# A change to a kernel

A Trainium2 kernel in raw Bass. Each change is traced through the code before it is run; then its result is given, and at the end why.

## The inputs

The reference program's inputs, by name, type and shape:

~~~text
L0_attn_hidden_states: float32 [1, 2048, 128]
L0_attn_Wq: float32 [128, 128]
L0_attn_bq: float32 [128]
L0_attn_Wk: float32 [128, 128]
L0_attn_bk: float32 [128]
L0_attn_Wv: float32 [128, 128]
L0_attn_bv: float32 [128]
L0_attn_Wo: float32 [128, 128]
L0_attn_bo: float32 [128]
L0_attn_rel_W: float32 [3, 256]
L0_attn_rel_b: float32 [3]
L0_attn_logical_bias: float32 [16, 3]
L0_attn_gate_W: float32 [16, 128]
L0_attn_gate_b: float32 [16]
L0_ffn_Wr1: float32 [128, 64]
L0_ffn_br1: float32 [64]
L0_ffn_ln_scale: float32 [64]
L0_ffn_ln_bias: float32 [64]
L0_ffn_Wr2: float32 [64, 8]
L0_ffn_br2: float32 [8]
L0_ffn_W1: float32 [8, 128, 1024]
L0_ffn_b1: float32 [8, 1024]
L0_ffn_W2: float32 [8, 512, 128]
L0_ffn_b2: float32 [8, 128]
~~~

## The kernel

This version passes the check below. Parts that the changes do not touch are left out, as marked.

~~~python
from contextlib import ExitStack
import concourse.bass as bass
from concourse import mybir
F32 = mybir.dt.float32
F16 = mybir.dt.float16
BF16 = mybir.dt.bfloat16
ALU = mybir.AluOpType
ACT = mybir.ActivationFunctionType
AX_X = mybir.AxisListType.X
P = 128
S, D = 2048, 128
H, HD = 16, 8
T = S // P
PAIRS = H // 2
SLOTS = 6
QPART = [0, 0, 1, 0, 2, 1]
KPART = [0, 1, 0, 2, 0, 1]
ROWS = 2 * SLOTS * HD
SROWS = ROWS + 2 * 3
IB = 16
BLOCKS = P // IB
CHUNKS = 2
CW = S // CHUNKS
JC = CW // P
GROUPS, GH = 4, 3
GW = GH * HD + 1
VW = HD + 1
NS = 512
MAXS = S // NS * H
PER_KEY_TILE = 5
E, F = 8, 512
FT = F // P
R1 = 64
FC = S // NS
LN_EPS, ROUTER_EPS = 1e-5, 1e-6
WSCALE = 256.0
CONST = [("wqT", D), ("wkT", D), ("wvT", D), ("woT", D), ("relI", 3), ("relJ", 3), ("gateT", H),
# ... lines 38 to 44 left out
CW_ALL = n
def build(nc, x, consts, w1, w2, out):
    q_dram = nc.dram_tensor("q_parts", [2, SLOTS, HD * PAIRS, S], BF16, kind="Internal").ap()
    a_dram = nc.dram_tensor("a_parts", [S, 4, H], F16, kind="Internal").ap()
    ctx = ExitStack()
    with ctx:
        def sb(name, shape, dt, c=ctx):
            return c.enter_context(nc.sbuf_tensor(name, shape, dt))
        def sem(name, c=ctx):
            return c.enter_context(nc.semaphore(name))
        psS = ctx.enter_context(nc.psum_tensor("psS", [P, 2, 2 * NS], F32))
        psO = ctx.enter_context(nc.psum_tensor("psO", [P, NS], F32))
        psM = ctx.enter_context(nc.psum_tensor("psM", [P, 2, NS], F32))
        psX = ctx.enter_context(nc.psum_tensor("psX", [P, NS], F32))
        banks = [psS[:, 0, 0:NS], psS[:, 0, NS:], psS[:, 1, 0:NS], psS[:, 1, NS:],
                 psO[:, :], psM[:, 0, :], psM[:, 1, :], psX[:, :]]
        cst = sb("cst", [P, CW_ALL], F32)
        def C(name):
            return cst[:, AT[name]]
        xs = sb("xs", [P, T, D], F32)
# ... lines 65 to 71 left out
def rstd_of_variance(nc, dve, done, eps, g):
    rstd, var, newton = g["rstd"][:, :], g["var"][:, :], g["newton"][:, :]
    nc.vector.tensor_scalar(var, g["mv"][:, :, 1], eps, None, ALU.add).then_inc(done, 1)
    dve.wait_ge(done, 1)
    nc.vector.reciprocal(rstd, var).then_inc(done, 1)
    dve.wait_ge(done, 3)
    nc.vector.tensor_tensor(newton, rstd, rstd, ALU.mult).then_inc(done, 1)
    dve.wait_ge(done, 4)
    nc.vector.scalar_tensor_tensor(newton, newton, -0.5, var, ALU.mult, ALU.mult).then_inc(done, 1)
    dve.wait_ge(done, 5)
    nc.vector.scalar_tensor_tensor(rstd, newton, 1.5, rstd, ALU.add, ALU.mult).then_inc(done, 1)
    dve.wait_ge(done, 6)
def rstd_root(nc, act, done, g):
    act.wait_ge(done, 2)
    nc.scalar.activation(g["rstd"][:, :], g["rstd"][:, :], ACT.Sqrt).then_inc(done, 1)
def attention(nc, outer, sb, sem, g):
    C, xs, banks = g["C"], g["xs"], g["banks"]
    psS, psO, psM, psX = g["psS"], g["psO"], g["psM"], g["psX"]
    stats, mv, rstd, cst = g["stats"], g["mv"], g["rstd"], g["cst"]
    q_dram, a_dram = g["q_dram"], g["a_dram"]
    with ExitStack() as ctx:
        kst = sb("kst", [SROWS, PAIRS, S], BF16, ctx)
        V = sb("V", [P, T, GROUPS, GW], F32, ctx)
# ... lines 95 to 108 left out
def fetch_q(sp, g, t):
    for z in range(2):
        src = g["q_dram"][z, :, :, :].rearrange("n (d a) s -> (n d) a s", a=PAIRS)
        sp.dma_start(g["qnext"][z * SLOTS * HD:(z + 1) * SLOTS * HD, :, z, :],
                     src[:, :, bass.ds(t * P, P)]).then_inc(g["q_in"], 16)
def largest_logit(nc, g, t, c, r):
    top, b, a = g["top"][c][:, :], g["beta"][:, r, c * CW:(c + 1) * CW], g["alpha"][:, bass.ds(t, 1), r]
    if r == 1:
        return nc.vector.tensor_scalar(top, b, a, 0.0, ALU.add, ALU.max)
    return nc.vector.scalar_tensor_tensor(top, b, a, top, ALU.add, ALU.max)
def less_largest(nc, g, t, c, r):
    return nc.vector.scalar_tensor_tensor(g["rel"][c][r][:, :], g["beta"][:, r, c * CW:(c + 1) * CW],
                                          g["alpha"][:, bass.ds(t, 1), r], g["top"][c][:, :], ALU.add, ALU.subtract)
def prepare(nc, sb, sem, g):
    C, xs, banks, x = g["C"], g["xs"], g["banks"], g["x"]
# ... lines 124 to 127 left out
    with ExitStack() as ctx:
# ... lines 129 to 148 left out
        QSCALE = float(HD) ** -0.5
        with nc.Block() as block:
            @block.sync
            def _(sp):
                xv = x.rearrange("(t p) d -> p t d", p=P)
                for c in range(FC):
                    sp.dma_start(xs[:, 4 * c:4 * c + 4, :], xv[:, 4 * c:4 * c + 4, :]).then_inc(s[f"loadx{c}"], 16)
                sp.wait_ge(s["kone"], 1)
                sp.dma_start(kst[ROWS:SROWS, 1:PAIRS, :],
                             kst[ROWS:SROWS, 0:1, :].to_broadcast([SROWS - ROWS, PAIRS - 1, S])).then_inc(s["k_ones"], 16)
                for part in range(3):
                    sp.wait_ge(s["k_parts"], part + 1)
                    for n in range(SLOTS):
                        if KPART[n] == part:
                            for z in range(2):
                                sp.dma_start(kst[(z * SLOTS + n) * HD:(z * SLOTS + n + 1) * HD, :, :],
                                             parts[z * (P // 2):(z + 1) * (P // 2), 1, part, :]).then_inc(s["k_in"], 16)
                    sp.wait_ge(s["q_parts"], part + 1)
                    for n in range(SLOTS):
                        if QPART[n] == part:
                            sp.dma_start(q_dram[:, n, :, :], parts[:, 0, part, :]).then_inc(s["q_out"], 16)
                sp.wait_ge(s["a_parts"], 2)
                sp.dma_start(a_dram.rearrange("(t p) a h -> p t (a h)", p=P),
                             gparts[:, :, :, :].rearrange("p t a h -> p t (a h)")).then_inc(s["a_out"], 16)
                sp.wait_ge(s["q_out"], 16 * SLOTS)
                sp.wait_ge(s["zero_q"], 1)
                fetch_q(sp, g, 0)
                sp.wait_ge(s["k_in"], 16 * 2 * SLOTS)
                sp.wait_ge(s["k_ones"], 16)
                sp.wait_ge(s["a_out"], 16)
            @block.gpsimd
            def _(pool):
                nc.gpsimd.memset(kst[ROWS:SROWS, 0, :], 1.0).then_inc(s["kone"], 1)
                pool.wait_ge(s["kone"], 1)
                nc.gpsimd.memset(V[:, :, :, GW - 1:GW], 1.0).then_inc(s["v_ones"], 1)
                pool.wait_ge(s["v_ones"], 1)
                nc.gpsimd.memset(V1[:, :, :, HD:VW], 1.0).then_inc(s["v_ones"], 1)
                nc.gpsimd.memset(g["qnext"][:, :, :, :], 0.0).then_inc(s["zero_q"], 1)
                pool.wait_ge(s["q_parts"], 1)
                nc.gpsimd.tensor_tensor(rest[:, 0, :], proj[:, 0, :], parts[:, 0, 0, :],
                                        ALU.subtract).then_inc(s["q_rest"], 1)
                pool.wait_ge(s["q_parts"], 2)
                nc.gpsimd.tensor_tensor(parts[:, 0, 2, :], rest[:, 0, :], parts[:, 0, 1, :],
                                        ALU.subtract).then_inc(s["q_parts"], 1)
            @block.vector
            def _(dve):
# ... lines 195 to 202 left out
                L = C("bias").rearrange("p (r h) -> p r h", h=H)
# ... lines 204 to 283 left out
            def _(act):
                act.dma_start(cst[:, :], consts).then_inc(s["load"], 16)
                rstd_root(nc, act, s["rs"], g)
                for c in range(FC):
                    act.wait_ge(s["xt_ps"], c + 1)
                    nc.scalar.copy(xT[:, c * NS:(c + 1) * NS], banks[c]).then_inc(s["xt_ready"], 1)
                act.wait_ge(s["w_ready"], 14)
                for c in range(FC):
                    act.wait_ge(s["mm_q"], c + 1)
                    nc.scalar.activation(proj[:, 0, c * NS:(c + 1) * NS], banks[c], ACT.Identity,
                                         bias=bqs[:, 0:1], scale=QSCALE).then_inc(s["q_evac"], 1)
                act.wait_ge(s["q_evac"], FC)
                nc.scalar.copy(parts[:, 0, 0, :], proj[:, 0, :]).then_inc(s["q_parts"], 1)
                for r in range(2):
                    for c in range(FC):
                        n = r * FC + c
                        act.wait_ge(s["mm_b"], n + 1)
                        nc.scalar.copy(beta[:, r, c * NS:(c + 1) * NS], banks[1 + n % 3]).then_inc(s["b_copied"], 1)
                        if n == 2:
                            act.wait_ge(s["gsum"], 2)
                            nc.scalar.activation(gate[:, :, :], gate[:, :, :], ACT.Exp,
                                                 scale=-1.0).then_inc(s["gexp"], 1)
                        if n == 5:
                            act.wait_ge(s["q_rest"], 1)
                            nc.scalar.copy(parts[:, 0, 1, :], rest[:, 0, :]).then_inc(s["q_parts"], 1)
            @block.tensor
            def _(pe):
                pe.wait_ge(s["load"], 16)
                for t in range(T):
                    pe.wait_ge(s["xn_ready"], t + 1)
                    ins = nc.tensor.transpose(banks[t // 4][:, (t % 4) * P:(t % 4 + 1) * P], xn[:, t, :], C("ident"))
                    if t % 4 == 3:
                        ins.then_inc(s["xt_ps"], 1)
                pe.wait_ge(s["xt_ready"], FC)
                for w, mm, first in (("wkT", "mm_k", 4), ("wqT", "mm_q", 0)):
                    for c in range(FC):
                        nc.tensor.matmul(banks[first + c], C(w), xT[:, c * NS:(c + 1) * NS],
                                         start=True, stop=True).then_inc(s[mm], 1)
                pe.wait_ge(s["w_ready"], 13)
                pe.wait_ge(s["k_evac"], FC)
                for t in range(T):
                    ins = nc.tensor.matmul(banks[4][:, t * (2 + H):(t + 1) * (2 + H)], xT[:, t * P:(t + 1) * P],
                                           wnat[:, :], start=True, stop=True)
                ins.then_inc(s["mm_n"], 1)
                def project_v(c):
                    for t in range(4):
                        ins = nc.tensor.matmul(banks[(5, 6, 7, 4)[c]][:, t * P:(t + 1) * P],
                                               xT[:, (4 * c + t) * P:(4 * c + t + 1) * P], C("wvT"), start=True, stop=True)
                    ins.then_inc(s["mm_v"], 1)
                for c in range(3):
                    project_v(c)
                pe.wait_ge(s["q_evac"], FC)
                for r in range(2):
                    for c in range(FC):
                        n = r * FC + c
                        if n >= 3:
                            pe.wait_ge(s["b_copied"], n - 2)
                        if n == 3:
                            pe.wait_ge(s["gsum"], 2)
                            project_v(3)
                        nc.tensor.matmul(banks[1 + n % 3], dJb[:, r, :], xT[:, c * NS:(c + 1) * NS],
                                         start=True, stop=True).then_inc(s["mm_b"], 1)
def attend(nc, sb, sem, g):
    C, xs, stats, mv = g["C"], g["xs"], g["stats"], g["mv"]
    psS, psO, psM, psX = g["psS"], g["psO"], g["psM"], g["psX"]
# ... lines 349 to 351 left out
    with ExitStack() as ctx:
# ... lines 353 to 359 left out
        ET = sb("ET", [P, 2, H, P], F32, ctx)
# ... lines 361 to 376 left out
        def by_pair(ap):
            return ap.rearrange("p (n z) -> p z n", z=2)
        def wait(eng, name, per, tile, more):
            if isinstance(tile, int) and per * tile + more <= 0:
                return
            eng.wait_ge(s[name], tile * per + more)
        with nc.Block() as block:
            @block.sync
            def _(sp):
                def load_stack(t, c):
                    wait(sp, f"pd{c}", 2, t, 2)
                    wait(sp, "scores", 2 * T, t, -2 * T + 2 * JC * (c + 1))
                    for b in range(BLOCKS):
                        for z in range(2):
                            sp.dma_start(pst[z * (P // 2):(z + 1) * (P // 2), c, b, :],
                                         pp[b * IB:(b + 1) * IB, c, :, :]).then_inc(s[f"st_in{c}"], 16)
                def load_q(t):
                    wait(sp, "cur", 4, t, 0)
                    fetch_q(sp, g, t)
                def load_shift(t):
                    wait(sp, "shT", 1, t, 1)
                    for z in range(2):
                        sp.dma_start(qnext[ROWS + 3 * z:ROWS + 3 * z + 3, :, z, :],
                                     shT[z * 3 * PAIRS:(z + 1) * 3 * PAIRS, :]).then_inc(s["sh_in"], 16)
                def tile(t, last):
                    load_stack(t, 0)
                    load_shift(t)
                    if not last:
                        load_q(t + 1)
                    load_stack(t, 1)
                for n in range(8):
                    part = (n % 4) // 2 + 2 * (n // 4)
                    first = n // 4 * (P // 2)
                    src = g["a_dram"][:, part, :].rearrange("(b i) h -> i b h", i=IB)
                    sp.dma_start(ast[first + n % 4:first + P // 2:4, :, :], src).then_inc(a_in, 16)
                tile(0, False)
                with sp.Fori(1, T - 1) as t:
                    tile(t, False)
                tile(T - 1, True)
            @block.gpsimd
            def _(pool):
                nc.gpsimd.memset(sh[:, :], 0.0).then_inc(s["zero_sh"], 1)
                def total(t, c):
                    wait(pool, f"ex{c}", 3, t, 2)
                    wait(pool, f"rc{c}", 1, t, 0)
                    nc.gpsimd.tensor_tensor(tot[c][:, :], rel[c][0][:, :], rel[c][1][:, :], ALU.add).then_inc(s[f"sm{c}"], 1)
                    wait(pool, f"ex{c}", 3, t, 3)
                    wait(pool, f"sm{c}", 2, t, 1)
                    nc.gpsimd.tensor_tensor(tot[c][:, :], tot[c][:, :], low[c][:, :], ALU.add).then_inc(s[f"sm{c}"], 1)
                def check(t, c):
                    wait(pool, f"ln{c}", 2, t, 2)
                    nc.gpsimd.tensor_tensor(top[c][:, :], tot[c][:, :], low[c][:, :], ALU.mult).then_inc(s[f"nt{c}"], 1)
                def products(t, c):
                    wait(pool, f"rc{c}", 1, t, 1)
                    for l in rel[c]:
                        nc.gpsimd.tensor_tensor(l[:, :], l[:, :], top[c][:, :], ALU.mult).then_inc(s[f"pr{c}"], 1)
                def lows(t, c):
                    for r, l in enumerate(rel[c]):
                        wait(pool, f"hi{c}", 2, t, r + 1)
                        nc.gpsimd.tensor_tensor(pp[:, c, 2 * r + 1, :], l[:, :], pp[:, c, 2 * r, :],
                                                ALU.subtract).then_inc(s[f"pd{c}"], 1)
                def diagonal(t):
                    wait(pool, "cur", 4, t, 0)
                    nc.gpsimd.tensor_tensor(
                        anext[:, :, :],
                        ast[:, bass.ds(t * BLOCKS, BLOCKS), :].rearrange("p b (h a) -> p (b h) a", a=1)
                        .to_broadcast([P, BLOCKS * H, IB]),
                        diag[:, :].rearrange("p (a i) -> p a i", a=1).to_broadcast([P, BLOCKS * H, IB]),
                        ALU.mult).then_inc(s["anext"], 1)
                def ahead(t):
                    total(t, 0)
                    check(t, 0)
                    total(t, 1)
                    products(t, 0)
                    lows(t, 0)
                    check(t, 1)
                    products(t, 1)
                    lows(t, 1)
                ahead(0)
                pool.wait_ge(a_in, 16 * 8)
                diagonal(0)
                nc.gpsimd.tensor_tensor(xs[:, :, :], xs[:, :, :],
                                        C("bo").rearrange("p (a d) -> p a d", a=1).to_broadcast([P, T, D]),
                                        ALU.add).then_inc(s["bo"], 1)
                with pool.Fori(0, T - 1) as t:
                    diagonal(t + 1)
                    ahead(t + 1)
            @block.scalar
            def _(act):
                def exps(t, j, u):
                    wait(act, "scores", 2 * T, t, 2 * j + u + 1)
                    if u == 0:
                        wait(act, "av", T, t, j - 1)
                    nc.scalar.activation(
                        ET[:, j % 2, 8 * u:8 * u + 8, :].rearrange("p h (v i) -> p v h i", v=2),
                        psS[:, u, :].rearrange("p (v h i) -> p v h i", v=2, h=8),
                        ACT.Exp).then_inc(s["exps"], 1)
                def rel_exps(t, c, n):
                    dst, src, sc = ((rel[c][0], rel[c][0], 1.0), (rel[c][1], rel[c][1], 1.0), (low[c], top[c], -1.0))[n]
                    wait(act, f"lg{c}", 4, t, min(3 + n, 4))
                    if n == 2:
                        wait(act, f"rc{c}", 1, t, 0)
                    nc.scalar.activation(dst[:, :], src[:, :], ACT.Exp, scale=sc).then_inc(s[f"ex{c}"], 1)
                def rough_reciprocal(t, c, n):
                    if n == 0:
                        wait(act, f"sm{c}", 2, t, 2)
                        nc.scalar.activation(low[c][:, :], tot[c][:, :], ACT.Ln).then_inc(s[f"ln{c}"], 1)
                    else:
                        wait(act, f"ln{c}", 2, t, 1)
                        nc.scalar.activation(low[c][:, :], low[c][:, :], ACT.Exp, scale=-1.0).then_inc(s[f"ln{c}"], 1)
                def high(t, c, r):
                    wait(act, f"pr{c}", 2, t, r + 1)
                    wait(act, f"st_in{c}", 32 * BLOCKS, t, 0)
                    nc.scalar.copy(pp[:, c, 2 * r, :], rel[c][r][:, :]).then_inc(s[f"hi{c}"], 1)
                def copy_outputs(t):
                    wait(act, "av", T, t, T)
                    wait(act, "o_ps", 1, t, 0)
                    nc.scalar.copy(osb[:, :], psO[:, :]).then_inc(s["o_sb"], 1)
                def copy_transposed(t):
                    wait(act, "aT_ps", 1, t, 1)
                    nc.scalar.copy(attT[:, :], psX[:, 0:P]).then_inc(s["aT"], 1)
                beside = {(2, 0): (rel_exps, 0, 0), (3, 0): (rel_exps, 0, 1), (3, 1): (rel_exps, 0, 2),
# ... lines 499 to 502 left out
                          (12, 1): (high, 1, 0), (13, 0): (high, 1, 1)}
                def tile(t, first, last):
                    for j in range(T):
                        for u in range(2):
                            exps(t, j, u)
                            if not first and (j, u) == (1, 0):
                                copy_outputs(t - 1)
                            if not last and (j, u) in beside:
                                step, c, n = beside[j, u]
                                step(t + 1, c, n)
                        if not first and j == 5:
                            copy_transposed(t - 1)
# ... lines 515 to 530 left out
            def _(dve):
                nc.vector.memset(psO[:, :], 0.0).then_inc(s["zero_o"], 1)
                def logits_top(t, c, r):
                    if r == 1:
                        wait(dve, f"pr{c}", 2, t, 0)
                    else:
                        wait(dve, f"lg{c}", 4, t, 1)
                    largest_logit(nc, g, t, c, r).then_inc(s[f"lg{c}"], 1)
                def logits(t, c, r):
                    wait(dve, f"lg{c}", 4, t, 2)
                    wait(dve, f"pd{c}", 2, t, 0)
                    less_largest(nc, g, t, c, r).then_inc(s[f"lg{c}"], 1)
                def newton(t, c):
                    wait(dve, f"nt{c}", 1, t, 1)
                    nc.vector.scalar_tensor_tensor(top[c][:, :], top[c][:, :], -2.0, low[c][:, :], ALU.add,
                                                   ALU.mult).then_inc(s[f"rc{c}"], 1)
                def maxima(t, lo, hi):
                    for m in range(lo, hi):
                        wait(dve, "mxs", MAXS, t, m + 1)
                        h, c = divmod(m, S // NS)
                        nc.vector.reduce_max(mx[:, h, c:c + 1], psM[:, m % 2, :], AX_X).then_inc(s["mxused"], 1)
# ... lines 552 to 569 left out
                def shift_rows(t):
                    wait(dve, "shps", 1, t, 1)
                    wait(dve, "sh_in", 32, t, 0)
                    nc.vector.tensor_copy(shT[:, :], psX[0:2 * 3 * PAIRS, 0:P]).then_inc(s["shT"], 1)
                def to_current(t):
                    wait(dve, "q_in", 32, t, 32)
                    wait(dve, "sh_in", 32, t, 32)
                    wait(dve, "anext", 1, t, 1)
                    for u in range(2):
                        wait(dve, "scores", 2 * T, t, u - 1)
                        nc.vector.tensor_copy(qcur[:, 4 * u:4 * u + 4, :, :],
                                              qnext[:, 4 * u:4 * u + 4, :, :]).then_inc(s["cur"], 1)
                        ac, an = (m[:, :, :].rearrange("p (b h) i -> p b (h i)", h=H)[:, :, u * P:(u + 1) * P]
                                  for m in (acur, anext))
                        nc.vector.tensor_copy(ac, an).then_inc(s["cur"], 1)
# ... lines 585 to 598 left out
                def residual(t):
                    wait(dve, "y_ps", 1, t, 1)
                    dve.wait_ge(s["bo"], 1)
                    nc.vector.tensor_tensor(xs[:, bass.ds(t, 1), :], xs[:, bass.ds(t, 1), :],
                                            psX[:, P:2 * P].rearrange("p (a d) -> p a d", a=1),
                                            ALU.add).then_inc(s["y"], 1)
                    wait(dve, "y", 1, t, 1)
                    nc.vector.bn_stats(stats[:, bass.ds(t, 1), :].rearrange("p a n -> p (a n)"),
                                       xs[:, bass.ds(t, 1), :].rearrange("p a d -> p (a d)")).then_inc(s["st"], 1)
                beside = {(0, 0): ((logits_top, 0, 1), (logits_top, 0, 0), (logits, 0, 0)), (1, 4): ((logits, 0, 1),),
                          (2, 4): ((logits_top, 1, 1),), (4, 4): ((logits_top, 1, 0),), (5, 4): ((logits, 1, 0),),
                          (6, 4): ((logits, 1, 1),), (7, 4): ((newton, 0),), (11, 4): ((newton, 1),)}
                def tile(t, first, last):
                    for j in range(T):
                        if not last:
# ... lines 614 to 646 left out
            def _(pe):
                def scores(t, j, u, v):
# ... lines 649 to 666 left out
                    if v == 1:
                        ins.then_inc(s["scores"], 1)
                def times_v(t, j, half):
                    if half == 0:
                        wait(pe, "exps", 2 * T, t, 2 * j + 2)
# ... lines 672 to 680 left out
                    if half == 1:
                        ins.then_inc(s["av"], 1)
                def maxima(t, lo, hi):
                    for m in range(lo, hi):
                        h, c = divmod(m, S // NS)
                        wait(pe, "mxused", MAXS, t, m - 1)
                        nc.tensor.matmul(psM[:, m % 2, :], qnext[0:ROWS, h // 2, h % 2, :],
                                         kst[0:ROWS, h // 2, c * NS:(c + 1) * NS], start=True,
                                         stop=True).then_inc(s["mxs"], 1)
                def shift(t):
                    wait(pe, "sh", 6, t, 6)
                    wait(pe, "y", 1, t, -1)
                    nc.tensor.transpose(psX[:, 0:P], sh[:, :], C("ident")).then_inc(s["shps"], 1)
                def outputs(t):
                    wait(pe, "o_sb", 1, t, 1)
                    wait(pe, "shT", 1, t, 2)
                    for gr in range(4):
                        ins = nc.tensor.transpose(psX[:, gr * P:(gr + 1) * P], osb[:, gr * P:(gr + 1) * P], C("ident"))
                    ins.then_inc(s["o_ps"], 1)
                def out_transpose(t):
                    wait(pe, "att", GH + 1, t, GH + 1)
                    nc.tensor.transpose(psX[:, 0:P], att[:, :, :].rearrange("p h d -> p (h d)"),
                                        C("ident")).then_inc(s["aT_ps"], 1)
                def out_project(t):
                    wait(pe, "aT", 1, t, 1)
                    nc.tensor.matmul(psX[:, P:2 * P], attT[:, :], C("woT"), start=True, stop=True).then_inc(s["y_ps"], 1)
                def tile(t, first, last):
                    for j in range(T):
                        if j % JC == 0:
# ... lines 710 to 743 left out
                for gr in range(4):
                    ins = nc.tensor.transpose(psX[:, gr * P:(gr + 1) * P], osb[:, gr * P:(gr + 1) * P], C("ident"))
                ins.then_inc(s["o_ps"], 1)
                out_transpose(T - 1)
                out_project(T - 1)
def experts(nc, sb, sem, g):
    C, xs, banks = g["C"], g["xs"], g["banks"]
    stats, mv, rstd, cst = g["stats"], g["mv"], g["rstd"], g["cst"]
    w1, w2, out = g["w1"], g["w2"], g["out"]
    with ExitStack() as ctx:
# ... lines 754 to 763 left out
        wts = sb("wts", [P, T, E], F32, ctx)
        wtT = sb("wtT", [P, P], F32, ctx)
        b2own = sb("b2own", [P, T, D], F32, ctx)
        w1s = sb("w1s", [P, 2, 2 * F], F32, ctx)
        w1p = sb("w1p", [P, 2, 2, 2 * F], F16, ctx)
        xp = sb("xp", [P, 2, S], F16, ctx)
        wscale = sb("wscale", [P, 1], F32, ctx)
        down_wts = sb("down_wts", [P, T, E], F32, ctx)
        w2s = sb("w2s", [P, 2, FT, D], F32, ctx)
        G = sb("G", [P, 2, NS], F32, ctx)
        hid = sb("hid", [P, 2, FT, NS], F32, ctx)
        b1s = sb("b1s", [P, 2, 2 * FT], F32, ctx)
        b1_dram = g["consts"][:, AT["b1"]]
        names = ["dv", "wsc", "rs", "xn", "xt_ps", "xt", "h_ps", "h", "hst", "hrs", "hn", "gelu", "hT_ps", "hT",
                 "l_ps", "lg", "ex", "r", "w", "wT_ps", "wT", "own", "b2_ps", "x2",
                 "w_in0", "w_in1", "w_hi0", "w_hi1", "w_lo0", "w_lo1", "b1_sc0", "b1_sc1", "x_hi", "x_lo", "wd", "x2ps", "x1ps", "gl", "hd", "yps", "acc", "out"]
        s = {n: sem("e_" + n, ctx) for n in names}
        UP = FC * FT
        START = {"gl": 3, "hd": 3, "yps": 2, "acc": T}
        def wait(eng, name, per, e, more):
            eng.wait_ge(s[name], e * per + more + START.get(name, 0))
        with nc.Block() as block:
            @block.sync
            def _(sp):
                def load(e, buf):
                    if not isinstance(e, int):
                        wait(sp, "yps", FC, e, -FC)
                    sp.dma_start(w1s[:, buf, :], w1[bass.ds(e, 1), :, :].rearrange("a c f -> c (a f)")).then_inc(s[f"w_in{buf}"], 16)
                    sp.dma_start(w2s[:, buf, :, :],
                                 w2[bass.ds(e, 1), :, :].rearrange("a (n p) d -> p (a n) d", p=P)).then_inc(s[f"w_in{buf}"], 16)
                    sp.dma_start(b1s[:, buf, :], b1_dram[:, bass.ds(e * 2 * FT, 2 * FT)]).then_inc(s[f"w_in{buf}"], 16)
                load(0, 0)
                load(1, 1)
                with sp.Fori(1, E // 2) as p:
                    load(2 * p, 0)
                    load(2 * p + 1, 1)
                for c in range(FC):
                    wait(sp, "acc", T, E - 1, 4 * (c + 1))
                    sp.dma_start(out.rearrange("(t p) d -> p t d", p=P)[:, 4 * c:4 * c + 4, :],
                                 xs[:, 4 * c:4 * c + 4, :]).then_inc(s["out"], 16)
                sp.wait_ge(s["out"], 16 * FC)
            @block.gpsimd
            def _(pool):
                def split(e, buf, pair):
                    pool.wait_ge(s[f"w_in{buf}"], pair * 48 + 48)
                    if not isinstance(e, int):
                        wait(pool, "x1ps", UP, e, -UP)
                    by = wscale[:, :].to_broadcast([P, 2 * F])
                    nc.gpsimd.tensor_tensor(w1p[:, buf, 0, :], w1s[:, buf, :], by, ALU.mult).then_inc(s[f"w_hi{buf}"], 1)
                    nc.gpsimd.tensor_tensor(w1s[:, buf, :], w1s[:, buf, :], by, ALU.mult).then_inc(s[f"w_hi{buf}"], 1)
                    pool.wait_ge(s[f"w_hi{buf}"], pair * 2 + 2)
                    nc.gpsimd.tensor_tensor(w1p[:, buf, 1, :], w1s[:, buf, :], w1p[:, buf, 0, :],
                                            ALU.subtract).then_inc(s[f"w_lo{buf}"], 1)
                    nc.gpsimd.tensor_tensor(b1s[:, buf, 0:FT], b1s[:, buf, 0:FT],
                                            wscale[:, :].to_broadcast([P, FT]), ALU.mult).then_inc(s[f"b1_sc{buf}"], 1)
                nc.gpsimd.memset(wscale[:, :], WSCALE).then_inc(s["wsc"], 1)
                pool.wait_ge(s["wsc"], 1)
                nc.gpsimd.tensor_copy(wr2[:, :], C("wr2")).then_inc(s["own"], 1)
                nc.gpsimd.tensor_tensor(b2own[:, :, :], C("b2").rearrange("p (a d) -> p a d", a=1).to_broadcast([P, T, D]),
                                        C("own").rearrange("p (t a) -> p t a", a=1).to_broadcast([P, T, D]),
                                        ALU.mult).then_inc(s["own"], 1)
                split(0, 0, 0)
                for c in range(FC):
                    cols = slice(c * NS, (c + 1) * NS)
                    pool.wait_ge(s["x_hi"], c + 1)
                    nc.gpsimd.tensor_tensor(xp[:, 1, cols], xT[:, cols], xp[:, 0, cols],
                                            ALU.subtract).then_inc(s["x_lo"], 1)
                split(1, 1, 0)
                with pool.Fori(1, E // 2) as p:
                    split(2 * p, 0, p)
                    split(2 * p + 1, 1, p)
            @block.vector
            def _(dve):
# ... lines 837 to 843 left out
                for c in range(2):
                    dve.wait_ge(s["h_ps"], c + 1)
                    nc.vector.tensor_tensor(hr[:, 8 * c:8 * c + 8, :], banks[4 + c].rearrange("p (t n) -> p t n", n=R1),
                                            C("br1").rearrange("p (a n) -> p a n", a=1).to_broadcast([P, 8, R1]),
                                            ALU.add).then_inc(s["h"], 1)
                dve.wait_ge(s["h"], 2)
                dve.wait_ge(s["xn"], T)
# ... lines 851 to 864 left out
                nc.vector.tensor_tensor(hr[:, :, :], hr[:, :, :], C("lnb").rearrange("p (a n) -> p a n", a=1).to_broadcast([P, T, R1]),
                                        ALU.add).then_inc(s["hn"], 1)
                dve.wait_ge(s["l_ps"], 2)
                for z in range(2):
                    nc.vector.tensor_tensor(lgt[:, z:T:2, :], banks[6 + z][:, 0:T // 2 * E].rearrange("p (t e) -> p t e", e=E),
                                            C("br2").rearrange("p (a e) -> p a e", a=1).to_broadcast([P, T // 2, E]),
                                            ALU.add).then_inc(s["lg"], 1)
                dve.wait_ge(s["lg"], 2)
                nc.vector.reduce_max(row[:, :], lgt[:, :, :], AX_X).then_inc(s["r"], 1)
# ... lines 874 to 890 left out
                nc.vector.tensor_tensor(flat(same), flat(same), C("before").rearrange("p (a n) -> p a n", a=1).to_broadcast([P, T, E * E]),
                                        ALU.mult).then_inc(s["r"], 1)
                dve.wait_ge(s["r"], 8)
                nc.vector.tensor_tensor(flat(pairs), flat(pairs), flat(same), ALU.add).then_inc(s["r"], 1)
                dve.wait_ge(s["r"], 9)
                nc.vector.reduce_sum(wts[:, :, :], pairs[:, :, :, :], AX_X).then_inc(s["r"], 1)
                dve.wait_ge(s["r"], 10)
                nc.vector.tensor_scalar(wts[:, :, :], wts[:, :, :], 1.5, None, ALU.is_lt).then_inc(s["r"], 1)
                dve.wait_ge(s["r"], 11)
                nc.vector.tensor_tensor(wts[:, :, :], wts[:, :, :], lgt[:, :, :], ALU.mult).then_inc(s["r"], 1)
                dve.wait_ge(s["r"], 12)
                nc.vector.reduce_sum(row[:, :], wts[:, :, :], AX_X).then_inc(s["r"], 1)
                dve.wait_ge(s["r"], 13)
                nc.vector.reciprocal(row[:, :], row[:, :]).then_inc(s["r"], 1)
                dve.wait_ge(s["r"], 14)
                nc.vector.tensor_tensor(wts[:, :, :], wts[:, :, :], row[:, :].rearrange("p (t a) -> p t a", a=1).to_broadcast([P, T, E]),
                                        ALU.mult).then_inc(s["w"], 1)
                dve.wait_ge(s["w"], 1)
                nc.vector.tensor_scalar(down_wts[:, :, :], wts[:, :, :], 1.0 / WSCALE, None, ALU.mult).then_inc(s["wd"], 1)
                dve.wait_ge(s["wT_ps"], 1)
                nc.vector.tensor_copy(wtT[:, :], banks[6][:, P:2 * P]).then_inc(s["wT"], 1)
                for c in range(FC):
                    dve.wait_ge(s["b2_ps"], c + 1)
                    v = xs[:, 4 * c:4 * c + 4, :]
                    nc.vector.tensor_tensor(v, v, banks[c].rearrange("p (t d) -> p t d", t=4), ALU.add).then_inc(s["x2"], 1)
                dve.wait_ge(s["x2"], FC)
                def up(e, buf, n):
                    c, ft = divmod(n, FT)
                    wait(dve, "x1ps", UP, e, n + 1)
                    wait(dve, "gl", UP, e, n + 1)
                    if ft == 0:
                        wait(dve, "yps", FC, e, c - 1)
                    nc.vector.scalar_tensor_tensor(hid[:, c % 2, ft, :], banks[3 + n % 3],
                                                   b1s[:, buf, ft:ft + 1], G[:, n % 2, :],
                                                   ALU.add, ALU.mult).then_inc(s["hd"], 1)
                def gather(e, c):
                    wait(dve, "yps", FC, e, c + 1)
                    for t in range(4):
                        wait(dve, "acc", T, e, 4 * c + t - T + 1)
                        nc.vector.scalar_tensor_tensor(xs[:, 4 * c + t, :], banks[6 + c % 2][:, t * P:(t + 1) * P],
                                                       down_wts[:, 4 * c + t, bass.ds(e, 1)], xs[:, 4 * c + t, :],
                                                       ALU.mult, ALU.add).then_inc(s["acc"], 1)
                dve.wait_ge(s["wd"], 1)
                dve.sem_inc(s["hd"], START["hd"])
                dve.sem_inc(s["acc"], START["acc"])
                def expert(e, buf, pair):
                    dve.wait_ge(s[f"b1_sc{buf}"], pair + 1)
                    for c in range(FC):
                        for ft in range(FT):
                            up(e, buf, c * FT + ft)
                            if ft == 1 and c > 0:
                                gather(e, c - 1)
                    gather(e, FC - 1)
                with dve.Fori(0, E // 2) as p:
                    expert(2 * p, 0, p)
                    expert(2 * p + 1, 1, p)
            @block.scalar
            def _(act):
                rstd_root(nc, act, s["rs"], g)
                for c in range(FC):
                    act.wait_ge(s["xt_ps"], c + 1)
                    nc.scalar.copy(xT[:, c * NS:(c + 1) * NS], banks[c]).then_inc(s["xt"], 1)
                for c in range(FC):
                    act.wait_ge(s["xt"], c + 1)
                    nc.scalar.copy(xp[:, 0, c * NS:(c + 1) * NS], xT[:, c * NS:(c + 1) * NS]).then_inc(s["x_hi"], 1)
                rstd_root(nc, act, s["hrs"], g)
                act.wait_ge(s["hn"], T + 2)
                nc.scalar.activation(hg[:, :, :], hr[:, :, :], ACT.Gelu_apprx_tanh).then_inc(s["gelu"], 1)
                for c in range(2):
                    act.wait_ge(s["hT_ps"], c + 1)
                    nc.scalar.copy(hT[:, 4 * c:4 * c + 4, :], banks[4 + c].rearrange("p (t n) -> p t n", n=P)).then_inc(s["hT"], 1)
                act.wait_ge(s["r"], 2)
                nc.scalar.activation(lgt[:, :, :], lgt[:, :, :], ACT.Exp).then_inc(s["ex"], 1)
                act.sem_inc(s["gl"], START["gl"])
                def expert(e, buf, pair):
                    act.wait_ge(s[f"w_in{buf}"], pair * 48 + 48)
                    for n in range(UP):
                        wait(act, "x2ps", UP, e, n + 1)
                        wait(act, "hd", UP, e, n - 1)
                        nc.scalar.activation(G[:, n % 2, :], banks[n % 3], ACT.Gelu_apprx_tanh,
                                             bias=b1s[:, buf, FT + n % FT:FT + n % FT + 1],
                                             scale=1.0 / WSCALE).then_inc(s["gl"], 1)
                with act.Fori(0, E // 2) as p:
                    expert(2 * p, 0, p)
                    expert(2 * p + 1, 1, p)
            @block.tensor
            def _(pe):
                for t in range(T):
                    pe.wait_ge(s["xn"], t + 1)
                    ins = nc.tensor.transpose(banks[t // 4][:, (t % 4) * P:(t % 4 + 1) * P], xn[:, t, :], C("ident"))
                    if t % 4 == 3:
                        ins.then_inc(s["xt_ps"], 1)
                pe.wait_ge(s["xt"], FC)
                for t in range(T):
                    ins = nc.tensor.matmul(banks[4 + t // 8][:, (t % 8) * R1:(t % 8 + 1) * R1], xT[:, t * P:(t + 1) * P],
                                           C("wr1"), start=True, stop=True)
                    if t % 8 == 7:
                        ins.then_inc(s["h_ps"], 1)
                pe.wait_ge(s["gelu"], 1)
                for t in range(T // 2):
                    ins = nc.tensor.transpose(banks[4 + t // 4][:, (t % 4) * P:(t % 4 + 1) * P],
                                              hg[:, 2 * t:2 * t + 2, :].rearrange("p t n -> p (t n)"), C("ident"))
                    if t % 4 == 3:
                        ins.then_inc(s["hT_ps"], 1)
                pe.wait_ge(s["hT"], 2)
                pe.wait_ge(s["own"], 1)
                for t in range(T):
                    z = R1 * (t % 2)
                    ins = nc.tensor.matmul(banks[6 + t % 2][:, t // 2 * E:(t // 2 + 1) * E], hT[z:z + R1, t // 2, :],
                                           wr2[z:z + R1, :], start=True, stop=True)
                    if t >= T - 2:
                        ins.then_inc(s["l_ps"], 1)
                pe.wait_ge(s["w"], 1)
                nc.tensor.transpose(banks[6][:, P:2 * P], wts[:, :, :].rearrange("p t e -> p (t e)"),
                                    C("ident")).then_inc(s["wT_ps"], 1)
                pe.wait_ge(s["wT"], 1)
                pe.wait_ge(s["own"], 2)
                for c in range(FC):
                    nc.tensor.matmul(banks[c], wtT[:, :], b2own[:, 4 * c:4 * c + 4, :].rearrange("p t d -> p (t d)"),
                                     start=True, stop=True).then_inc(s["b2_ps"], 1)
                pe.wait_ge(s["x2"], FC)
                pe.wait_ge(s["x_lo"], FC)
                def up(e, buf, n):
                    c, ft = divmod(n, FT)
                    for half, done, used, bank in ((1, "x2ps", "gl", n % 3), (0, "x1ps", "hd", 3 + n % 3)):
                        wait(pe, used, UP, e, n - 2)
                        for k, (wpart, xpart) in enumerate(((0, 0), (0, 1), (1, 0))):
                            ins = nc.tensor.matmul(banks[bank], w1p[:, buf, wpart, half * F + ft * P:half * F + (ft + 1) * P],
                                                   xp[:, xpart, c * NS:(c + 1) * NS], start=k == 0, stop=k == 2)
                        ins.then_inc(s[done], 1)
                def down(e, buf, c):
                    wait(pe, "hd", UP, e, FT * (c + 1))
                    wait(pe, "acc", T, e, 4 * (c - 1))
                    for t in range(4):
                        for ft in range(FT):
                            ins = nc.tensor.matmul(banks[6 + c % 2][:, t * P:(t + 1) * P],
                                                   hid[:, c % 2, ft, t * P:(t + 1) * P], w2s[:, buf, ft, :],
                                                   start=ft == 0, stop=ft == FT - 1)
                    ins.then_inc(s["yps"], 1)
                def expert(e, buf, pair):
                    pe.wait_ge(s[f"w_lo{buf}"], pair + 1)
                    for c in range(FC):
                        for ft in range(FT):
                            up(e, buf, c * FT + ft)
                            if ft == 1 and c > 0:
                                down(e, buf, c - 1)
                    down(e, buf, FC - 1)
                pe.sem_inc(s["yps"], START["yps"])
                with pe.Fori(0, E // 2) as p:
                    expert(2 * p, 0, p)
                    expert(2 * p + 1, 1, p)
_NAMES = ["attn_Wq", "attn_bq", "attn_Wk", "attn_bk", "attn_Wv", "attn_bv", "attn_Wo", "attn_bo", "attn_rel_W",
          "attn_rel_b", "attn_logical_bias", "attn_gate_W", "attn_gate_b", "ffn_Wr1", "ffn_br1", "ffn_ln_scale",
          "ffn_ln_bias", "ffn_Wr2", "ffn_br2", "ffn_b1", "ffn_b2"]
def kernel(**inputs):
    import numpy as np
    import concourse.bacc as bacc
    from concourse.bass_utils import run_bass_kernel_spmd
    g = {n: np.asarray(inputs["L0_" + n]) for n in _NAMES}
    packed = np.zeros((P, CW_ALL), np.float32)
    def put(name, a):
        packed[:, AT[name]] = a
    for name, src in (("wvT", "attn_Wv"), ("woT", "attn_Wo"), ("gateT", "attn_gate_W")):
        put(name, g[src].T)
    by_row = np.arange(D).reshape(PAIRS, 2, HD).transpose(1, 2, 0).ravel()
    put("wqT", g["attn_Wq"][by_row].T)
    put("wkT", g["attn_Wk"][by_row].T)
# ... lines 1058 to 1066 left out
    put("diag", np.tile(np.repeat(np.eye(IB, dtype=np.float32), 4, axis=0), (2, 1)))
    put("wr1", g["ffn_Wr1"])
    put("wr2", np.tile(g["ffn_Wr2"], (2, 1)))
    put("b2", np.tile(g["ffn_b2"], (T, 1)))
# ... lines 1071 to 1075 left out
    for name, a in (("x", np.asarray(inputs["L0_attn_hidden_states"])[0]), ("consts", packed),
                    ("w1", np.asarray(inputs["L0_ffn_W1"])), ("w2", np.asarray(inputs["L0_ffn_W2"]))):
        arrays[name] = np.ascontiguousarray(a)
        aps.append(nc.dram_tensor(name, a.shape, F32, kind="ExternalInput").ap())
    out = nc.dram_tensor("out", (S, D), F32, kind="ExternalOutput").ap()
# ... lines 1081 to 1084 left out
~~~

## The check

Each version is built for the chip and then run in the instruction-level simulator with its race detector on. The run must end, and the outputs must be finite and agree with the reference within bounds. A version can fail by a data race, a semaphore race, a deadlock, NaN or inf, wrong values, a read of memory that it has not written, or a refusal by the build. The simulator fills memory that was never written with NaN and refuses most reads of bytes that still belong to an earlier tile. The race detector takes semaphore waits and drains, with what follows from them, as order. Queue order serves between TensorE's matmuls and transposes, except in the row-tile case below; on another engine it does not order a compute instruction's write after an earlier compute instruction's read, whatever the distance. It also counts as data races, when nothing orders them, two engines on one PSUM bank and 32-partition quadrant, reads included; two matmuls from different row tiles of one tiling mode into one bank and quadrant; and two Pool instructions in which different Q7 cores both read or both write the same 16 partitions, the cores being counted from each operand's start partition. A wait on an engine's compute instruction covers its earlier compute instructions. Most reads of SBUF or PSUM bytes last written under another tensor's name are refused, padding included.

## Change 1, to the kernel above

~~~diff
--- before.py
+++ after.py
@@ -779,8 +779,11 @@
                  "w_in0", "w_in1", "w_hi0", "w_hi1", "w_lo0", "w_lo1", "b1_sc0", "b1_sc1", "x_hi", "x_lo", "wd", "x2ps", "x1ps", "gl", "hd", "yps", "acc", "out"]
         s = {n: sem("e_" + n, ctx) for n in names}
         UP = FC * FT
+        AHEAD = 3
         START = {"gl": 3, "hd": 3, "yps": 2, "acc": T}
         def wait(eng, name, per, e, more):
+            if isinstance(e, int) and e * per + more <= 0:
+                return
             eng.wait_ge(s[name], e * per + more + START.get(name, 0))
         with nc.Block() as block:
             @block.sync
@@ -912,7 +915,7 @@
                 for c in range(FC):
                     dve.wait_ge(s["b2_ps"], c + 1)
                     v = xs[:, 4 * c:4 * c + 4, :]
-                    nc.vector.tensor_tensor(v, v, banks[c].rearrange("p (t d) -> p t d", t=4), ALU.add).then_inc(s["x2"], 1)
+                    nc.vector.tensor_tensor(v, v, banks[7 - c % 2].rearrange("p (t d) -> p t d", t=4), ALU.add).then_inc(s["x2"], 1)
                 dve.wait_ge(s["x2"], FC)
                 def up(e, buf, n):
                     c, ft = divmod(n, FT)
@@ -923,27 +926,31 @@
                     nc.vector.scalar_tensor_tensor(hid[:, c % 2, ft, :], banks[3 + n % 3],
                                                    b1s[:, buf, ft:ft + 1], G[:, n % 2, :],
                                                    ALU.add, ALU.mult).then_inc(s["hd"], 1)
-                def gather(e, c):
-                    wait(dve, "yps", FC, e, c + 1)
+                def gather(e, c, back=0):
+                    wait(dve, "yps", FC, e, c + 1 - back * FC)
                     for t in range(4):
-                        wait(dve, "acc", T, e, 4 * c + t - T + 1)
+                        wait(dve, "acc", T, e, 4 * c + t - T + 1 - back * T)
                         nc.vector.scalar_tensor_tensor(xs[:, 4 * c + t, :], banks[6 + c % 2][:, t * P:(t + 1) * P],
-                                                       down_wts[:, 4 * c + t, bass.ds(e, 1)], xs[:, 4 * c + t, :],
+                                                       down_wts[:, 4 * c + t, bass.ds(e - back, 1)], xs[:, 4 * c + t, :],
                                                        ALU.mult, ALU.add).then_inc(s["acc"], 1)
                 dve.wait_ge(s["wd"], 1)
                 dve.sem_inc(s["hd"], START["hd"])
                 dve.sem_inc(s["acc"], START["acc"])
-                def expert(e, buf, pair):
+                def expert(e, buf, pair, first=False):
                     dve.wait_ge(s[f"b1_sc{buf}"], pair + 1)
                     for c in range(FC):
                         for ft in range(FT):
                             up(e, buf, c * FT + ft)
                             if ft == 1 and c > 0:
                                 gather(e, c - 1)
-                    gather(e, FC - 1)
-                with dve.Fori(0, E // 2) as p:
+                            elif ft == 1 and not first:
+                                gather(e, FC - 1, back=1)
+                expert(0, 0, 0, first=True)
+                expert(1, 1, 0)
+                with dve.Fori(1, E // 2) as p:
                     expert(2 * p, 0, p)
                     expert(2 * p + 1, 1, p)
+                gather(E - 1, FC - 1)
             @block.scalar
             def _(act):
                 rstd_root(nc, act, s["rs"], g)
@@ -1000,16 +1007,6 @@
                                            wr2[z:z + R1, :], start=True, stop=True)
                     if t >= T - 2:
                         ins.then_inc(s["l_ps"], 1)
-                pe.wait_ge(s["w"], 1)
-                nc.tensor.transpose(banks[6][:, P:2 * P], wts[:, :, :].rearrange("p t e -> p (t e)"),
-                                    C("ident")).then_inc(s["wT_ps"], 1)
-                pe.wait_ge(s["wT"], 1)
-                pe.wait_ge(s["own"], 2)
-                for c in range(FC):
-                    nc.tensor.matmul(banks[c], wtT[:, :], b2own[:, 4 * c:4 * c + 4, :].rearrange("p t d -> p (t d)"),
-                                     start=True, stop=True).then_inc(s["b2_ps"], 1)
-                pe.wait_ge(s["x2"], FC)
-                pe.wait_ge(s["x_lo"], FC)
                 def up(e, buf, n):
                     c, ft = divmod(n, FT)
                     for half, done, used, bank in ((1, "x2ps", "gl", n % 3), (0, "x1ps", "hd", 3 + n % 3)):
@@ -1018,27 +1015,48 @@
                             ins = nc.tensor.matmul(banks[bank], w1p[:, buf, wpart, half * F + ft * P:half * F + (ft + 1) * P],
                                                    xp[:, xpart, c * NS:(c + 1) * NS], start=k == 0, stop=k == 2)
                         ins.then_inc(s[done], 1)
-                def down(e, buf, c):
-                    wait(pe, "hd", UP, e, FT * (c + 1))
-                    wait(pe, "acc", T, e, 4 * (c - 1))
+                pe.wait_ge(s["w_lo0"], 1)
+                pe.wait_ge(s["x_lo"], FC)
+                for n in range(AHEAD):
+                    up(0, 0, n)
+                pe.wait_ge(s["w"], 1)
+                nc.tensor.transpose(banks[6][:, P:2 * P], wts[:, :, :].rearrange("p t e -> p (t e)"),
+                                    C("ident")).then_inc(s["wT_ps"], 1)
+                pe.wait_ge(s["wT"], 1)
+                pe.wait_ge(s["own"], 2)
+                for c in range(FC):
+                    if c >= 2:
+                        pe.wait_ge(s["x2"], c - 1)
+                    nc.tensor.matmul(banks[7 - c % 2], wtT[:, :], b2own[:, 4 * c:4 * c + 4, :].rearrange("p t d -> p (t d)"),
+                                     start=True, stop=True).then_inc(s["b2_ps"], 1)
+                def down(e, buf, c, back=0):
+                    wait(pe, "hd", UP, e, FT * (c + 1) - back * UP)
+                    wait(pe, "acc", T, e, 4 * (c - 1) - back * T)
                     for t in range(4):
                         for ft in range(FT):
                             ins = nc.tensor.matmul(banks[6 + c % 2][:, t * P:(t + 1) * P],
                                                    hid[:, c % 2, ft, t * P:(t + 1) * P], w2s[:, buf, ft, :],
                                                    start=ft == 0, stop=ft == FT - 1)
                     ins.then_inc(s["yps"], 1)
-                def expert(e, buf, pair):
+                def expert(e, buf, pair, first=False):
                     pe.wait_ge(s[f"w_lo{buf}"], pair + 1)
                     for c in range(FC):
                         for ft in range(FT):
-                            up(e, buf, c * FT + ft)
+                            n = c * FT + ft
+                            if not (first and n < AHEAD):
+                                up(e, buf, n)
                             if ft == 1 and c > 0:
                                 down(e, buf, c - 1)
-                    down(e, buf, FC - 1)
+                            elif ft == 1 and not first:
+                                down(e, 1 - buf, FC - 1, back=1)
                 pe.sem_inc(s["yps"], START["yps"])
-                with pe.Fori(0, E // 2) as p:
+                pe.wait_ge(s["x2"], FC)
+                expert(0, 0, 0, first=True)
+                expert(1, 1, 0)
+                with pe.Fori(1, E // 2) as p:
                     expert(2 * p, 0, p)
                     expert(2 * p + 1, 1, p)
+                down(E - 1, 1, FC - 1)
 _NAMES = ["attn_Wq", "attn_bq", "attn_Wk", "attn_bk", "attn_Wv", "attn_bv", "attn_Wo", "attn_bo", "attn_rel_W",
           "attn_rel_b", "attn_logical_bias", "attn_gate_W", "attn_gate_b", "ffn_Wr1", "ffn_br1", "ffn_ln_scale",
           "ffn_ln_bias", "ffn_Wr2", "ffn_br2", "ffn_b1", "ffn_b2"]
~~~

### Trace

1. Hunks in order.
 - `AHEAD = 3`; `wait` in `experts` returns early for an integer `e` with `e * per + more <= 0`.
 - DVE's b2 add reads `banks[7 - c % 2]` instead of `banks[c]` (semaphores `b2_ps`, `x2`).
 - DVE `gather` gains `back`, which alters the `yps` and `acc` counts and the `down_wts` column. `expert` delays `gather(e, 3)` into the next expert; experts 0 and 1 are peeled, and a last `gather` follows the loop.
 - PE: the transpose of `wts` and the b2 matmuls move behind three `up(0, 0, n)`, with b2 in banks 7 and 6.
 - PE `down` gains `back` and is delayed likewise; `x2` is waited for later; the same two experts are peeled; a last `down` follows.

2. The early return. Which waits vanish, and did any carry order?
 - PE `up(0,0,n)` for n = 0, 1, 2 asks `gl` and `hd` for n-2, that is -2, -1, 0, so all are skipped. Formerly they waited for 1, 2, 3, met by `act.sem_inc(s["gl"], 3)` and `dve.sem_inc(s["hd"], 3)`.
 - For n = 3 the wait is `gl` ≥ 1+3 = 4: the ACT read of bank 0 by n = 0 is finished. `hd` ≥ 4 says the same of bank 3.
 - DVE `up` at e = 0: `yps` for c = 0, 1 (-1, 0) is skipped, and for c = 2 it is ≥ 3, the first `down`. The halves of `hid` have no earlier reader, so the skipped pair guarded nothing.
 - `down(0,·,0)` and `down(0,·,1)` skip `acc` (-4, 0). Banks 6 and 7 were last read by the b2 adds, and `pe.wait_ge(s["x2"], FC)` stands before `expert(0, ...)`.
 - SP's closing `acc` wait has e = 7, so its number is positive and the wait stays.

3. The ahead matmuls. Are banks 0 to 5 free, and are the operands written?
 - Banks 0-3 held the x transposes. ACT copies them under `xt`, and PE waited `pe.wait_ge(s["xt"], FC)`.
 - Banks 4, 5 held the first router product, read by DVE before `gelu`, then the transposes of `hg`, read by ACT under `hT`; PE waited `s["hT"], 2`. Logits sit in banks 6, 7, not touched here.
 - `w1p` of buffer 0: `pe.wait_ge(s["w_lo0"], 1)`; Pool waits for `w_hi0` ≥ 2 before the low part, so both parts are covered.
 - `xp`: `x_lo` ≥ 4 covers the low part, and Pool's `x_hi` waits cover the high part transitively.
 - Can this hang? Pool's `split(0,0,0)` waits only for `w_in0`, the `wsc` increment and its own `w_hi0`; `x_lo` needs `x_hi`, from ACT copies after `xt`. None needs a PE instruction behind the new waits, and the `l_ps` matmuls are already issued.

4. b2 through banks 7 and 6. Does any access overlap?
 - The transpose into `banks[6][:, P:2 * P]` follows `w` ≥ 1, which DVE reaches after its logits reads of banks 6 and 7 (`lg` ≥ 2).
 - The logits matmuls alternate row tiles (z = 0, 64) with one bank per row tile. DVE's `l_ps` ≥ 2 and then `w` put them before the new writes.
 - c = 0 writes bank 7 and c = 1 bank 6, after `wT`, so DVE's copy out of bank 6 is over. c = 2 waits `x2` ≥ 1 (bank 7 read) and c = 3 `x2` ≥ 2 (bank 6 read). DVE waits `b2_ps` ≥ c+1 and picks the same `7 - c % 2`. Each access keeps a semaphore across the two engines.
 - The add has one PSUM input and one SBUF input, which PSUM's single VectorE read port allows.

5. ACT beside this: its `x2ps` ≥ 1 can now pass while b2 runs, so it may read bank 0 and DVE later bank 3, different from 6 and 7. ACT's loop still starts at e = 0 and waits `hd` ≥ 2, met by DVE's `sem_inc` after `wd`. DVE reaches that without needing ACT's G. PE's next `up`, n = 3, comes after b2, and DVE supplies `x2` before its first `up`, so there is no cycle.

6. The delayed `down`, by hand.
 - PE expert 1: `up(1,0)`, `up(1,1)`, then `down(1, 0, 3, back=1)`: `hd` ≥ 16+16-16+3 = 19, all 16 of expert 0; `acc` ≥ 16+8-16+16 = 24, so `gather(0,1)` has freed bank 7. `1 - buf` = 0 selects expert 0's `w2s`.
 - Then `down(1,1,0)`: `acc` ≥ 16-4+16 = 28, twelve gathers, so `gather(0,2)` has freed bank 6. `down(1,1,1)`: ≥ 32, `gather(0,3)` done. These agree with the banks.
 - Middle, e = 4: `hd` ≥ 64+3 and `acc` ≥ 64-8+16 = 72, which is 56 gathers = 3·16+8. Correct.
 - Last: `down(7, 1, 3)`: `hd` ≥ 112+16+3; buffer 1 is right for expert 7.

7. `hid` reuse. DVE `up(e, c=0)` writes half 0, needing `down(e-1,2)`: `yps` ≥ 4e-1+2, the third `down` of e-1. For c = 1 it is 4e+2, the delayed one. At e = 1: 5, then 6. PE issues the delayed `down` after `up(e,1)`, and DVE needs it only at n = 4 and in the gather after n = 1. That closes without a ring.

8. The delayed `gather`. e = 1, back = 1: `yps` ≥ 4+4-4+2 = 6, the fourth `down`. `acc`: 16+12+t-15-16 = t-3, ≤ 0 for t = 0..3, skipped; xs tile 12+t was last written by the b2 add, and `dve.wait_ge(s["x2"], FC)` covers it. e = 2: `acc` ≥ t+13+16, exactly `gather(0,3)` at t. The column `e - back` is 0 there for e = 1 and 2p-1 or 2p in the loop, in range from p = 1. After the loop `gather(7,3)`: `yps` ≥ 28+4+2 = 34 = 32 downs plus 2. Increments stay in the order of `4 * c + t`, so SP's 144 means all tiles.

9. Reloads beside delayed reads. `load(2, 0)` waits `yps` ≥ 6, after `down(0,3)` read `w2s` buffer 0; that `down` waited for all `hd` of expert 0, so `b1s` reads by DVE and ACT are over, and Pool's split precedes through `w_lo0` and `b1_sc0`. PE waits `w_lo0` ≥ 2 for expert 2, which needs `load(2)`, which needs `down(0,3)` inside expert 1: issued earlier. `load(3, 1)` needs `down(1,3)`, inside expert 2, while `w_lo1` ≥ 2 is asked only at expert 3. Pool's `x1ps` for e = 2 is ≥ 16; the three ahead products count among these, each once because of `not (first and n < AHEAD)`.

10. Semaphore order. `pe.sem_inc(s["yps"], 2)` now precedes the `x2` wait, yet still every `down`; the lowest wait on `yps` is now 3 and needs an actual `down` above the 2. `x2ps` and `x1ps` come from PE matmuls, which the Trainium skill's TensorE page says complete in program order. No wait turns out to be met by two different increments.

11. Weighing. The riskiest new access is the ahead product into banks 0-5, closed by the `xt`, `gelu` and `hT` waits, with b2 moved out to banks 6 and 7; next comes the delayed `down` on bank 7, closed by `acc` ≥ 8 past the previous expert. Some early `experts` lines are left out, none deciding here. The forecast is a pass.

Verdict before the run: it passes the check (chance of passing: 88 in 100).

### Result

The version failed with a data race.

~~~text
PsumBankConflict: PSUM bank conflict (core 0): Activation READ(psS) and the earlier PE WRITE(psS) both use PSUM bank 0, partitions 0-31, and nothing orders them: the earlier instruction is PE instruction #11648 and engine Activation is only synchronized with PE instructions through #11642.
Prior Instruction I-6129 :  PE Matmult out=[dt.float32@psS_set:[[2048, 128], [1, 512]]] in=[dt.float16@xp_set:[[4096, 128], [1, 512]], dt.float16@w1p_set+3584:[[4096, 128], [1, 128]]] start_tensor_calc=False stop_tensor_calc=True tile_size=(128, 128) tile_position=(0, 0)  update:S[e_x2ps]++1
Current Instruction I-5768 : ACT Activation wait:S[e_hd]>=R[Activation_tmp_5765] out=[dt.float32@G_set+512:[[1024, 128], [1, 512]]] in=[dt.float32@psS_set:[[2048, 128], [1, 512]], dt.float32@b1s_set+7:[[16, 128], [1, 1]], 0.00390625, 0] func=ActivationFunctionType.Gelu_apprx_tanh  update:S[e_gl]++1
~~~

## Trying a fix

The earlier PE write, `w1p_set+3584` with `xp_set`, is buffer 1, low part, `half` 1, `ft` 0: product n = 0 of an odd expert, bank 0. The ACT read, `G_set+512` with `b1s_set+7`, is n = 15 of the even expert before it, and 15 % 3 is 0 too. Bank numbers restart with each expert, while `up` asks `gl` and `hd` only for n - 2: at n = 0 that covers the previous expert through n = 13. Formerly `down(e, buf, FC - 1)` closed each expert and waited for all its `hd`; the delayed `down` lets `up` pass. Bank 3 under `hd` has the same gap. With the bank numbers left as they are, a repair must make n = 0 wait for all 16 predecessors. The shared wait in `up` mends both banks and keeps `down` delayed; n = 1 and 2 already suffice.

~~~diff
--- before.py
+++ after.py
@@ -1011,5 +1011,5 @@
                     c, ft = divmod(n, FT)
                     for half, done, used, bank in ((1, "x2ps", "gl", n % 3), (0, "x1ps", "hd", 3 + n % 3)):
-                        wait(pe, used, UP, e, n - 2)
+                        wait(pe, used, UP, e, n - 2 if n else 0)
                         for k, (wpart, xpart) in enumerate(((0, 0), (0, 1), (1, 0))):
                             ins = nc.tensor.matmul(banks[bank], w1p[:, buf, wpart, half * F + ft * P:half * F + (ft + 1) * P],
~~~

At n = 0 of expert e, `gl` and `hd` now reach 16e + 3, so the reads of banks 0 and 3 by n = 15 are over. For e = 0 the integer test still skips the wait. No ring appears: the last ACT and DVE products of an expert need at most `down(e, buf, 2)`, already issued. The remaining risk is a second fault hidden in the delayed gathers or the b2 banks, whose counts come out right by hand. Chance of passing: 88 in 100.

The patched version passed the check.

The run bears out the shared wait. The message names bank 0 alone; the gap at bank 3 is read from the code, since neither half was tested alone. The patched version was not run on a chip. It cures the fault with exactly the order needed at n = 0. It gives up part of the overlap across experts: `hd` is now waited for in full before the second half of n = 0, so the delayed `down` finds its `hd` count already met.

## Why change 1 failed

A wait at `n - 2` frees a slot only where its last user is at least three products back; with `UP` = 16 that fails at n = 0 of every expert after the first, whose slot was used one product before. Before the change, the closing `down` supplied the order.

The rule is the check's, and the Trainium skill's PSUM page agrees: two engines on one bank and quadrant at once collide. A run on the chip could go wrong: `PSUM_COLLISION` with wrong data read, or the product overwritten before ACT reads it.

The trace in hindsight. Step 6 wrote "`up(1,0)`, `up(1,1)`, then `down(1, 0, 3, back=1)`" and checked only the `down` calls; the products now ahead of the delayed one were never tested against the last reads of banks 0 and 3. Step 2 took the ring's waits for e = 0 alone, n = 0 to 3, where the distance of three holds, and step 3 tested the banks only at the start.

Putting e = 1, n = 0 into `wait(pe, used, UP, e, n - 2)` gives 17, while n = 15's read raises `gl` to 19. The order that the removed `down(e, buf, FC - 1)` carried over the banks was not listed, and step 11's closing of banks 0-5 covers only the ahead products.

Step 5 is also wrong that ACT may read bank 0 while b2 runs: its first product waits for `hd` ≥ 2, and DVE raises `hd` only after `dve.wait_ge(s["x2"], FC)`. This did not decide the result.

To carry over. When a wait-bearing call at a loop's end is delayed past the next iteration's first writes, recompute the ring slot and wait count across the wrap, above all where the trip count (16) is not a multiple of the ring (3).
